# A change to a kernel

A Trainium2 kernel in raw Bass. Each change is traced through the code before it is run; then its result is given, and at the end why.

## The inputs

The reference program's inputs, by name, type and shape:

~~~text
x: float32 [4, 512, 512]
ctx_2048: float32 [4, 512, 512]
mask_BxS2_bk0: bool [4, 512]
L0_attn_in_proj_w: float32 [2320, 512]
L0_attn_out_proj_w: float32 [512, 1024]
L0_attn_D: float32 [16]
L0_attn_dt_bias: float32 [16]
L0_attn_A_log: float32 [16]
L0_attn_bnorm_w: float32 [128]
L0_attn_cnorm_w: float32 [128]
L0_attn_ln_w: float32 [512]
L0_attn_ln_b: float32 [512]
L0_ffn_W_r: float32 [512, 1]
L0_ffn_b_r: float32 [1]
L0_ffn_W1: float32 [512, 2048]
L0_ffn_b1: float32 [2048]
L0_ffn_W2: float32 [2048, 512]
L0_ffn_b2: float32 [512]
L0_ffn_position_ids: int32 [4, 1024]
L0_ffn_cache_position: int32 [1024]
L1_attn_weight_qkv: float32 [768, 512]
L1_attn_weight_proj: float32 [512, 512]
L1_ffn_w1: float32 [1408, 512]
L1_ffn_w2: float32 [512, 1408]
L1_ffn_w3: float32 [1408, 512]
~~~

## The kernel

This version passes the check below. Parts that the changes do not touch are left out, as marked.

~~~python
from contextlib import ExitStack
import numpy as np
import concourse.bass as bass
from concourse import mybir
# ... lines 5 to 16 stand in the diff
TPB = SEQ // P
KD = D // P
EPS = 1e-5
DI, DS, NH, HD = 1024, 128, 16, 64
DPROJ = 2 * DI + 2 * DS + NH
HG = 4
NG = NH // HG
SLOTS = 128
DFF = 2048
KF = DFF // P
WCHUNKS = 3
AH, AKV, AHD = 16, 4, 32
R = AH // AKV
AGS = (R + 2) * AHD
QKV = AKV * AGS
SCALE = float(D) ** -0.5
ASCALE = float(AHD) ** -0.5
HID = 1408
KH = HID // P
ABS, QUARTERS = 8, 4
MAGIC = 1.5 * 2.0 ** 23
FP8_MAX = 448.0
HANDED_ON = {"squared": ("bc_squared", NT), "d_mean": ("bc_turned", NT), "e_mean": ("bcT_ready", NT),
             "f_mean": ("pair_done", NT), "e_normal": ("cb_ready", NT), "f_centred": ("sums_done", NT),
             "f_scale": ("ex_ready", NT), "f_rounded": ("y_skip", NT), "h_scale": ("x_scaled", NT),
             "h_rounded": ("out_done", NT), "h_gain": ("bc_scaled", NT), "v_ready": ("y_done", 2 * NT),
             "q_step": ("y_gated", 2 * NT), "u_mean": ("y_turned", 2 * NT), "v_mean": ("y_added", 2 * NT)}
class Waits:
    def __init__(self, engine, sig):
        self.engine, self.sig, self.seen = engine, sig, {}
    def wait_ge(self, name, count):
        if self.seen.get(name, 0) < count:
            self.engine.wait_ge(self.sig(name), count + HANDED_ON.get(name, (name, 0))[1])
            self.seen[name] = count
class Steps:
    def __init__(self):
        self.n = 0
    def next(self):
        self.n += 1
# ... lines 56 to 60 left out
        self.of, self.let_go = {}, {}
# ... lines 62 to 66 left out
        self.of[key] = self.banks[at]
        long, after = self.held[key[0]]
# ... lines 69 to 73 left out
class Region:
    def __init__(self, nc, start, end):
        self.nc, self.at, self.end = nc, start, end
    def room(self, shape, dt):
        size = SIZE[dt]
# ... lines 79 to 81 left out
    def one(self, name, shape, dt=F32):
        at, self.at = self.at, self.at + self.room(shape, dt)
        assert self.at <= self.end, (name, self.at, self.end)
        return self.nc.alloc_sbuf_tensor_at(name, list(shape), dt, offset=at)
    def ring(self, name, count, shape, dt=F32):
        return [self.one(f"{name}_{n}", shape, dt) for n in range(count)]
def decoder_kernel(nc, x_in, ctx_in, ctxT_in, mask_in, win_in, wout_in, d_in, dtb_in, alog_in, bw_in, cw_in,
                   lnw_in, lnb_in, wr_in, br_in, w1_in, b1_in, w2_in, b2_in, wqkv_in, wproj_in,
                   f1_in, f2_in, f3_in, out):
    with ExitStack() as top:
        signals = {}
        def sig(name):
            name = HANDED_ON.get(name, (name, 0))[0]
            if name not in signals:
                signals[name] = top.enter_context(nc.semaphore(name))
            return signals[name]
# ... lines 98 to 131 left out
        land_at = [ph.at]
        da_hi, da_lo = (ph.ring(n, 4, [P, HG // 2, P], F32R) for n in ("da_hi", "da_lo"))
        land_at.append(ph.at)
        wgt = ph.ring("wgt", NG, [P, HG, P])
        land_at.append(ph.at)
        y = ph.ring("y", 2, [P, DI])
        land_at.append(ph.at)
        yT_hi, yT_lo = ph.one("yT_hi", [P, DI], F32R), ph.one("yT_lo", [P, DI], F32R)
        off = ph.one("off", [P, 512])
        state = ph.one("state", [P, DI])
        land = [Region(nc, at, top_end).one(f"land_{n}", [P, KD * 512]) for n, at in enumerate(land_at)]
        cuts = [(2 * DI, DPROJ), (DI, DI + 512), (DI + 512, 2 * DI), (0, 512), (512, DI)]
        todo = [(win_hi[:, :, a:b], win_lo[:, :, a:b], win_in[:, :, a:b], b - a) for a, b in cuts]
        todo += [(wout_hi[:, a:a + KD, :], wout_lo[:, a:a + KD, :], wout_in[:, a:a + KD, :], D)
                 for a in range(0, DI // P, KD)]
        NP = len(todo)
        lands = [0, 1, 2, 3, 1, 2, 3]
        rounds = [lands[:n].count(lands[n]) for n in range(NP)]
        groups = [(0, 0, 1), (0, 1, TPB)] + [(b, 0, TPB) for b in range(1, BATCH)]
        def group_of(i):
            return min(i, 1) if i < TPB else i // TPB + 1
        def piece_view(n):
            return land[lands[n]][:, 0:KD * todo[n][3]].rearrange("p (k n) -> p k n", k=KD)
        def heads(ap, a, b):
            return ap[:, a:b].unsqueeze(2).broadcast_to([P, b - a, HD])
        def by_head(ap):
            return ap.rearrange("p (h d) -> p h d", d=HD)
        def order_of(m):
            b, c = divmod(m, TPB)
            return 3 * b + c - 1, 3 * b + c
        rt = Region(nc, fixed.at, top_end)
        gathered_hi, gathered_lo = (rt.one(n, [P, KD, BATCH * SLOTS], F32R) for n in ("gathered_hi", "gathered_lo"))
        place_start = rt.at
        place = rt.ring("place", BATCH, [P, SEQ])
        route = rt.ring("route", BATCH, [P, 8, TPB])
        place_end = rt.at
        b1, b2 = rt.one("b1", [P, KF]), rt.one("b2", [P, D])
        spare_end = rt.at
        in_win = (win_end - rt.at) // (KD * SEQ * SIZE[F32])
# ... lines 171 to 179 stand in the diff
        wchunk = [chunk_place.ring(f"wchunk{m}", WCHUNKS, [P, D]) for m in range(2)]
        qtmp_start = chunks_start - 2 * SEQ * SIZE[F32]
        qtmp = Region(nc, qtmp_start, chunks_start).one("qtmp", [P, 2 * SEQ])
        ph = Region(nc, rt.at, qtmp_start)
        ctx = ph.ring("ctx", 2, [P, TPB, D])
        mk = ph.ring("mk", 2, [P, SEQ], U8)
        hide = ph.ring("hide", 2, [P, SEQ])
        wr, br = ph.one("wr", [P, D]), ph.one("br", [P, 1])
        before = ph.one("before", [P, P])
        count = ph.one("count", [P, SLOTS])
        tops = ph.one("tops", [P, BATCH])
        b_mv = ph.ring("b_mv", 2, [P, 8])
        c_mv = ph.ring("c_mv", 2, [P, 8])
        b_squares = ph.one("b_squares", [P, D], BF16)
        b_u, b_uT = ph.ring("b_u", 2, [P, D]), ph.ring("b_uT", 2, [P, D])
        sc = ph.ring("sc", 3, [P, SEQ])
        pT = ph.ring("pT", 2, [P, SEQ])
        sm = ph.ring("sm", 3, [P, 6])
        u3 = ph.ring("u3", 2, [P, TPB, D])
        wrow, spare = ph.one("wrow", [P, SEQ]), ph.one("spare", [P, SEQ])
        pick = ph.one("pick", [P, TPB, SLOTS])
        ph = Region(nc, rt.at, qtmp_start)
        blk_start = ph.at
        half_hi, half_lo = ([ph.ring(f"{n}{m}", 2, [P, D], F32R) for m in range(2)] for n in ("half_hi", "half_lo"))
        c_h = ph.ring("c_h", 2, [P, BATCH * SLOTS])
        hT_hi, hT_lo = (ph.ring(n, 2, [P, BATCH * SLOTS], F32R) for n in ("hT_hi", "hT_lo"))
        stage = ph.one("stage", [P, KD * HID])
        wqkv_start = ph.at
        wqkv = ph.one("wqkv", [P, KD, QKV])
        wqkv_end = ph.at
        absd = ph.one("absd", [P, KD * HID // ABS])
        stages = [first_stage, stage, stage]
        blk_place = Region(nc, blk_start, wqkv_start)
        blk = blk_place.ring("blk", BATCH, [P, D])
        blk_end = blk_place.at
        wqkv_hi = Region(nc, fixed.at, place_start).one("wqkv_hi", [P, KD, QKV], F32R)
        wqkv_lo = Region(nc, wqkv_start, wqkv_end).one("wqkv_lo", [P, KD, QKV], F32R)
        late = [Region(nc, place_start, place_end), Region(nc, blk_start, blk_end)]
        half_start = wqkv_start - KD * HID * SIZE[F32] // 2
        after_ternary = [Region(nc, half_start, wqkv_start)]
        work = [Region(nc, fixed.at + KD * QKV * SIZE[F32R], place_start), Region(nc, place_end, spare_end),
                Region(nc, wqkv_end, qtmp_start), Region(nc, blk_end, half_start), Region(nc, qtmp_start, top_end)]
        wproj = work[3].one("wproj", [P, KD, D])
        def spread(name, number, shape, dt=F32, parts=work):
            made = []
            for k in range(number):
                part = next(p for p in parts if p.end - p.at >= Region.room(p, shape, dt) or p is parts[-1])
                made.append(part.one(f"{name}_{k}", shape, dt))
# ... lines 228 to 244 left out
        g = spread("g", 1, [P, HID], parts=late)[0]
        hqT = spread("hqT", 1, [P, HID], BF16, parts=late)[0]
        f_h = spread("f_h", 1, [P, HID], parts=late)[0]
        fq = spread("fq", 2, [P, D], BF16, parts=late)
        fqT = spread("fqT", 1, [P, D], BF16, parts=after_ternary)[0]
        hq = spread("hq", 2, [P, HID], BF16)
        order = [s * TPB + j for j in range(TPB) for s in range(BATCH)]
        parts = [(0, 512), (512, 1024), (1024, HID)]
# ... lines 253 to 279 left out
        def tensor_program(e):
# ... lines 281 to 430 left out
            def turn_p(i):
                bank = banks.claim(w, ("p", i), "pT_ready", i + 1)
                w.wait_ge("exped", i + 1)
                turn(bank, sc[i % 3], TPB, ident).then_inc(sig("p_turned"), 1)
# ... lines 435 to 450 left out
            def spread_tops(n):
                b, c = divmod(n, TPB)
                if c:
                    return
                w.wait_ge("tops_made", b + 1)
                e.transpose(banks.of["limits", b][:, P:P + KD * KD], tops[0:KD * KD, b:b + 1].broadcast_to([KD * KD, P]),
                            ident[0:KD * KD, 0:KD * KD]).then_inc(sig("limits_turned"), 1)
            def spread_weights(n):
                b, c = divmod(n, TPB)
                if c < TPB - 1:
                    return
                bank = banks.claim(w, ("row", b), "route_kept", 3 * b + 1)
                w.wait_ge("weighed", b + 1)
                for c in range(TPB):
                    made = e.transpose(bank[:, c * P:(c + 1) * P], route[b][:, 2, c:c + 1].broadcast_to([P, P]),
                                       ident[:])
                made.then_inc(sig("route_turn"), 1)
            def positions(n):
                b, c = divmod(n, TPB)
                if c < TPB - 1:
                    return
                bank = banks.claim(w, ("pos", b), "route_step", 7 * b + 6)
                w.wait_ge("consts", 10)
                w.wait_ge("route_step", 7 * b + 5)
                e.matmul(bank[:, 0:TPB], before[:], route[b][:, 4, :], start=True, stop=False)
                e.matmul(bank[:, 0:TPB], ones[:], route[b][:, 5, :], start=False, stop=True).then_inc(
                    sig("route_turn"), 1)
            def gather(n):
                b, c = divmod(n, TPB)
                if c < TPB - 1:
                    return
                bank = banks.claim(w, ("rows", b), "gathered_lo", b + 1)
                w.wait_ge("picked", b + 1)
                for k in range(KD):
                    made = product(bank[:, k * P:(k + 1) * P],
                                   [(u3[b % 2][:, c, k * P:(k + 1) * P], pick[:, c, :]) for c in range(TPB)])
                made.then_inc(sig("route_turn"), 1)
            def turn_pick(n):
                b, c = divmod(n, TPB)
                if c < TPB - 1:
                    return
                bank = banks.claim(w, ("place", b), "route_kept", 3 * b + 3)
# ... lines 493 to 515 stand in the diff
            banks.use([n for n in range(8) if banks.banks[n] not in accs])
            def ffn_up(f):
                bank = banks.claim(w, ("up", f), "hT_hi", f + 1)
                w.wait_ge("gathered_lo", BATCH)
                w.wait_ge("half_lo_0", f + 1)
                hi, lo = half_hi[0][f % 2], half_lo[0][f % 2]
                pairs = []
                for k in range(KD):
                    cols = slice(k * P, (k + 1) * P)
                    pairs += thrice(hi[:, cols], lo[:, cols], gathered_hi[:, k, :], gathered_lo[:, k, :])
                product(bank[:], pairs).then_inc(sig("up_done"), 1)
            def ffn_down(f):
                w.wait_ge("hT_lo", f + 1)
                w.wait_ge("half_lo_1", f + 1)
                for b in range(BATCH):
                    slots = slice(b * SLOTS, (b + 1) * SLOTS)
                    made = product(accs[b][:], thrice(hT_hi[f % 2][:, slots], hT_lo[f % 2][:, slots],
                                                      half_hi[1][f % 2][:], half_lo[1][f % 2][:]),
                                   start=f == 0, stop=f == KF - 1)
                made.then_inc(sig("down_done"), 1)
            def ternary_total(n):
                bank = banks.claim(w, ("total", n), "total_kept", n + 1)
                w.wait_ge("abs_summed", ABS * (n + 1))
                e.matmul(bank[:, 0:ABS], ones[:], abs_sum[:], start=True, stop=True).then_inc(sig("totalled"), 1)
            ffn_up(0)
            for f in range(KF):
                if f in (0, 6, 13):
                    ternary_total((0, 6, 13).index(f))
                if f + 1 < KF:
                    ffn_up(f + 1)
                ffn_down(f)
            def scatter(n):
                i = order[n]
                b, c = divmod(i, TPB)
                bank = banks.claim(w, ("scatter", n), "x_routed", n + 1)
                w.wait_ge("blk_ready", b + 1)
                e.matmul(bank[:], place[b][:, c * P:(c + 1) * P], blk[b][:], start=True, stop=True).then_inc(
                    sig("scattered"), 1)
            def turn_du(n):
# ... lines 555 to 589 left out
            def f_up(n):
                for p, (a, b) in enumerate(parts):
                    bank = banks.claim(w, ("g", n, p), "g_ready", 3 * n + p + 1)
                    w.wait_ge("fq_turned", 16 * n + 16)
                    w.wait_ge("ternary", 3 * QUARTERS)
                    product(bank[:, 0:b - a], [(fqT[:, k * P:(k + 1) * P], f1[:, k, a:b]) for k in range(KD)]
                            ).then_inc(sig("g_done"), 1)
                    bank = banks.claim(w, ("h", n, p), "h_ready", 3 * n + p + 1)
                    product(bank[:, 0:b - a], [(fqT[:, k * P:(k + 1) * P], f3[:, k, a:b]) for k in range(KD)]
                            ).then_inc(sig("h_done"), 1)
            def f_down(n):
                bank = banks.claim(w, ("down", n), "x_done", n + 1)
                w.wait_ge("hq_turned", 16 * n + 16)
                product(bank[:], [(hqT[:, k * P:(k + 1) * P], f2[:, k, :]) for k in range(KH)]).then_inc(
                    sig("f_done"), 1)
            banks.use(range(8))
            for n in range(NT + 5):
                t0, t1, t2, t3, t4, t5 = (n - lag if 0 <= n - lag < NT else None for lag in range(6))
# ... lines 608 to 620 left out
                if t3 is not None:
                    turn_eu(t3)
                if t5 is not None:
                    f_down(t5)
                if t4 is not None:
                    f_up(t4)
        def vector_program(e):
# ... lines 628 to 641 left out
            def normal(i):
# ... lines 643 to 646 left out
                e.tensor_scalar(un[:], x[i][:], a_mv[b % 2][:, c, 0:1], a_rs[b % 2][:, 2, c:c + 1],
                                ALU.subtract, ALU.mult).then_inc(sig("u_ready"), 1)
# ... lines 649 to 656 left out
            def low_uT(i):
                w.wait_ge("uT_hi", i + 1)
                e.tensor_tensor(a_uT_lo[i % 2][:].rearrange("p k n -> p (k n)"), un[:],
                                a_uT_hi[i % 2][:].bitcast(F32).rearrange("p k n -> p (k n)"),
                                ALU.subtract).then_inc(sig("uT_lo"), 1)
            def low_piece(n):
                w.wait_ge("win_hi", n + 1)
                hi, lo, _, _ = todo[n]
                e.tensor_tensor(lo, piece_view(n), hi.bitcast(F32), ALU.subtract).then_inc(sig("win_lo"), 1)
# ... lines 666 to 728 left out
            def gate_y(m, n):
# ... lines 730 to 735 left out
                part = y[m % 2][:, cols]
                e.tensor_tensor(part, part, banks.of["y", m, n][:], ALU.add).then_inc(sig("y_added"), 1)
                w.wait_ge("z_ready", 2 * m + 2)
                w.wait_ge("y_added", 2 * m + n + 1)
                e.tensor_tensor(part, part, zs[m % 2][:, cols], ALU.mult).then_inc(sig("y_gated"), 1)
            def gate_z(i, n):
                part = zs[i % 2][:, n * 512:(n + 1) * 512]
                w.wait_ge("z_tanh", 2 * i + n + 1)
                e.scalar_tensor_tensor(out=part, in0=part, scalar=1.0, in1=banks.of["proj_z", i, 3 + n][:],
# ... lines 745 to 754 left out
            def add_state(m):
# ... lines 756 to 759 left out
                for n in range(2):
                    bank, part = banks.of["state", m, n], state[:, n * 512:(n + 1) * 512]
                    w.wait_ge("state_done", 2 * si + n + 1)
                    if c:
                        w.wait_ge("state_decayed", 2 * b + c)
                        e.tensor_tensor(part, part, bank[:], ALU.add).then_inc(sig("state_ready"), 1)
                    else:
                        if b:
                            w.wait_ge("off_done", 6 * b)
                        e.tensor_copy(part, bank[:]).then_inc(sig("state_ready"), 1)
            def low_yT(k, n):
                cols = slice(n * 512, (n + 1) * 512)
                w.wait_ge("yT_hi", 2 * k + n + 1)
                e.tensor_tensor(yT_lo[:, cols], banks.of["yT", k, n][:], yT_hi[:, cols].bitcast(F32),
                                ALU.subtract).then_inc(sig("yT_lo"), 1)
# ... lines 775 to 856 left out
            def to_fp8(val, tmp, done, n):
# ... lines 858 to 867 left out
                e.tensor_tensor(val, val, tmp, ALU.subtract).then_inc(sig(done), 1)
# ... lines 869 to 950 left out
            def low_gathered(n):
                b, c = divmod(n, TPB)
                if c < TPB - 1:
                    return
                slots = slice(b * SLOTS, (b + 1) * SLOTS)
                w.wait_ge("route_kept", 3 * b + 2)
                e.tensor_tensor(gathered_lo[:, :, slots], banks.of["rows", b][:].rearrange("p (k s) -> p k s", k=KD),
                                gathered_hi[:, :, slots].bitcast(F32), ALU.subtract).then_inc(sig("gathered_lo"), 1)
# ... lines 959 to 973 left out
            def memory_scales(n):
                b, c = divmod(n, TPB)
                if c:
                    return
                _, safe, inv, deq = (bscale[:, b, n, :] for n in range(4))
                w.wait_ge("limits_turned", 2 * b + 2)
                e.tensor_scalar(safe, banks.of["limits", b][:, P:P + KD * KD], 1e-6, None, ALU.max).then_inc(
                    sig("scale_step"), 1)
                w.wait_ge("scale_step", 3 * b + 1)
                e.tensor_scalar(deq, safe, 1.0 / FP8_MAX, None, ALU.mult)
                e.reciprocal(inv, safe).then_inc(sig("scale_step"), 1)
                w.wait_ge("scale_step", 3 * b + 2)
                e.tensor_scalar(inv, inv, FP8_MAX, None, ALU.mult).then_inc(sig("scale_step"), 1)
            def memory_magic(b, n):
                part = wq[:, b].rearrange("p k n -> p (k n)")[:, n * 2 * SEQ:(n + 1) * 2 * SEQ]
                w.wait_ge("q_step", 4 * (2 * b + n) + 1)
                e.tensor_scalar(qtmp[:].bitcast(U32), part.bitcast(U32), 0x7F800000, None, ALU.bitwise_and).then_inc(
                    sig("vector_step"), 1)
                w.wait_ge("vector_step", own.next())
                e.tensor_scalar(qtmp[:], qtmp[:], 2.0 ** -6, 1.5 * 2.0 ** 20, ALU.max, ALU.mult).then_inc(
                    sig("fp8_magic"), 1)
            def quantise(n, half):
                b, c = divmod(n, TPB)
                if c == TPB - 1 and b < BATCH - 1:
                    memory_magic(b, half)
            w.wait_ge("x_mixed", NT)
            def low_half(m, f):
                w.wait_ge(f"half_hi_{m}", f + 1)
                e.tensor_tensor(half_lo[m][f % 2][:], wchunk[m][f % WCHUNKS][:], half_hi[m][f % 2][:].bitcast(F32),
                                ALU.subtract).then_inc(sig(f"half_lo_{m}"), 1)
            def ternary_scale(n):
                w.wait_ge("totalled", n + 1)
                e.tensor_reduce(fs[:, 4 * n + 3:4 * n + 4], banks.of["total", n][:, 0:ABS], AX.X, ALU.add).then_inc(
                    sig("total_kept"), 1)
                w.wait_ge("total_kept", n + 1)
                e.tensor_scalar(fs[:, 4 * n + 1:4 * n + 2], fs[:, 4 * n + 3:4 * n + 4], 1.0 / (D * HID), EPS,
                                ALU.mult, ALU.max).then_inc(sig("vector_step"), 1)
                w.wait_ge("vector_step", own.next())
                e.reciprocal(fs[:, 4 * n + 2:4 * n + 3], fs[:, 4 * n + 1:4 * n + 2]).then_inc(sig("vector_step"), 1)
                w.wait_ge("vector_step", own.next())
            def ternary_part(n, q):
                cols = slice(q * KD * HID // QUARTERS, (q + 1) * KD * HID // QUARTERS)
                part = stages[n][:, cols]
                dst = (f1, f3, f2)[n][:].rearrange("p a b -> p (a b)")[:, cols]
                w.wait_ge("vector_step", own.n)
                e.tensor_scalar(part, part, fs[:, 4 * n + 2:4 * n + 3], 1.0, ALU.mult, ALU.min).then_inc(
                    sig("vector_step"), 1)
                w.wait_ge("vector_step", own.next())
                e.tensor_scalar(part, part, -1.0, MAGIC, ALU.max, ALU.add).then_inc(sig("vector_step"), 1)
# ... lines 1023 to 1039 stand in the diff
                    weigh(t4)
# ... lines 1041 to 1061 stand in the diff
                                ALU.subtract).then_inc(sig("hT_lo"), 1)
            def low_qkv(n):
                cols = slice(n * KD // 2, (n + 1) * KD // 2)
                w.wait_ge("wqkv_hi", n + 1)
                e.tensor_tensor(wqkv_lo[:, cols, :], wqkv[:, cols, :], wqkv_hi[:, cols, :].bitcast(F32),
                                ALU.subtract).then_inc(sig("wqkv_lo"), 1)
            for f in range(KF):
                low_h(f)
                if f + 1 < KF:
                    low_half(1, f + 1)
                if f + 2 < KF:
                    low_half(0, f + 2)
                if f in (4, 6):
                    memory_magic(BATCH - 1, f // 2 - 2)
                if f in (0, 7, 14):
                    ternary_scale((0, 7, 14).index(f))
                for n, first in enumerate((0, 7, 14)):
                    if first <= f < first + QUARTERS:
                        ternary_part(n, f - first)
            w.wait_ge("small_loaded", 144)
            w.wait_ge("down_done", KF)
            for b in range(BATCH):
                e.tensor_tensor(blk[b][:], banks.of["acc", b][:], b2[:], ALU.add).then_inc(sig("blk_ready"), 1)
            low_qkv(0)
            low_qkv(1)
            def add_routed(n):
                i = order[n]
                b, c = divmod(i, TPB)
                w.wait_ge("x_kept", i + 1)
                w.wait_ge("scattered", n + 1)
                e.scalar_tensor_tensor(out=x[i][:], in0=banks.of["scatter", n][:], scalar=route[b][:, 2, c:c + 1],
                                       in1=x[i][:], op0=ALU.mult, op1=ALU.add,
                                       accum_out=d_sum[:, n:n + 1]).then_inc(sig("x_routed"), 1)
            def low_du(n):
                w.wait_ge("uT_hi", 2 * NT + n + 1)
                e.tensor_tensor(d_uT_lo[:], banks.of["du", n][:], d_uT_hi[:].bitcast(F32), ALU.subtract).then_inc(
                    sig("uT_lo"), 1)
            def attend_scores(n):
                s = n % BATCH
# ... lines 1101 to 1104 left out
            def attend_softmax(n):
# ... lines 1106 to 1119 left out
                e.tensor_tensor(by_key(low), by_key(raw), top_.unsqueeze(1).broadcast_to([P, s + 1, AH]),
                                ALU.subtract).then_inc(sig("at_step"), 1)
# ... lines 1122 to 1183 left out
            def f_quantise(n):
# ... lines 1185 to 1189 left out
                e.tensor_scalar(fq[n % 2][:], fu[:], MAGIC, 127.0, ALU.subtract, ALU.min).then_inc(
# ... lines 1191 to 1206 left out
            def h_quantise(n):
# ... lines 1208 to 1210 left out
                e.tensor_scalar(hq[n % 2][:], f_h[:], MAGIC, 127.0, ALU.subtract, ALU.min).then_inc(
# ... lines 1212 to 1220 left out
            for n in range(NT + 5):
                t0, t1, t2, t3, t4, t5 = (n - lag if 0 <= n - lag < NT else None for lag in range(6))
                if t5 is not None:
                    f_gate(t5, 2)
# ... lines 1225 to 1228 left out
                if t5 is not None:
                    h_scale(t5)
                if t4 is not None:
                    add_to_x(t4, "e", "crossed", d_mv[2][t4 % 2], "f", "x_crossed")
                if t5 is not None:
                    h_quantise(t5)
                if t3 is not None:
                    e_fp8(t3)
# ... lines 1237 to 1253 left out
                if t5 is not None:
                    add_down(t5)
# ... lines 1256 to 1263 left out
        def scalar_program(e):
# ... lines 1265 to 1400 left out
            def square_v(i):
                square_rows(i, "v", c_mv[i % 2])
# ... lines 1403 to 1421 left out
            def exp_scores(i):
                s = sm[i % 3]
                w.wait_ge("bias_ready", i + 1)
                e.activation(sc[i % 3][:], sc[i % 3][:], ACT.Exp, bias=s[:, 1:2], scale=SCALE,
                             accum_out=s[:, 3:4]).then_inc(sig("exped"), 1)
            def keep_pT(i):
                w.wait_ge("p_turned", i + 1)
                if i >= 2:
                    w.wait_ge("recalled", i - 1)
                e.activation(pT[i % 2][:], banks.of["p", i][:], ACT.Copy).then_inc(sig("pT_ready"), 1)
# ... lines 1432 to 1436 left out
                if b:
                    w.wait_ge("route_step", 7 * (b - 1) + 1)
                e.activation(wrow[:], banks.of["row", b][:], ACT.Copy).then_inc(sig("route_kept"), 1)
            def high_gathered(n):
                b, c = divmod(n, TPB)
                if c < TPB - 1:
                    return
                w.wait_ge("route_turn", 4 * b + 3)
                e.activation(gathered_hi[:, :, b * SLOTS:(b + 1) * SLOTS],
                             banks.of["rows", b][:].rearrange("p (k s) -> p k s", k=KD), ACT.Copy).then_inc(
                    sig("route_kept"), 1)
            def keep_place(n):
                b, c = divmod(n, TPB)
                if c < TPB - 1:
                    return
                w.wait_ge("route_turn", 4 * b + 4)
                e.activation(place[b][:], banks.of["place", b][:], ACT.Copy).then_inc(sig("route_kept"), 1)
            def high_half(m, f):
                w.wait_ge(f"wchunk_loaded_{f % WCHUNKS}", 32 * (f // WCHUNKS + 1))
                if f >= 2:
                    w.wait_ge(("up_done", "down_done")[m], f - 1)
                else:
                    w.wait_ge("recalled", NT)
                e.activation(half_hi[m][f % 2][:], wchunk[m][f % WCHUNKS][:], ACT.Copy).then_inc(
                    sig(f"half_hi_{m}"), 1)
            def sum_abs(n, part):
                cols = slice(part * KD * HID // ABS, (part + 1) * KD * HID // ABS)
                w.wait_ge(f"stage_loaded_{part // (ABS // 2)}", 16 * (n + 1))
                if n:
                    w.wait_ge("totalled", n)
                    w.wait_ge("abs_summed", ABS * n + part)
                elif part:
                    w.wait_ge("abs_summed", part)
                e.activation((absd if n else first_absd)[:], stages[n][:, cols], ACT.Abs,
                             accum_out=abs_sum[:, part:part + 1]).then_inc(sig("abs_summed"), 1)
            def sum_first(n):
                if n >= NT - ABS:
                    sum_abs(0, n + ABS - NT)
# ... lines 1475 to 1507 stand in the diff
                if f >= 2:
                    w.wait_ge("hT_lo", f - 1)
                    w.wait_ge("down_done", f - 1)
                for dst in (c_h[f % 2], hT_hi[f % 2]):
                    made = e.activation(dst[:], banks.of["up", f][:], ACT.Gelu_apprx_tanh, bias=b1[:, f:f + 1])
                made.then_inc(sig("hT_hi"), 1)
            def keep_x(i):
                b, c = divmod(i, TPB)
                w.wait_ge("kept_ready", 4 * b + 4)
                e.activation(x[i][:], x[i][:], ACT.Identity, bias=route[b][:, 0, c:c + 1],
                             scale=route[b][:, 1, c:c + 1]).then_inc(sig("x_kept"), 1)
            w.wait_ge("gathered_lo", BATCH)
            w.wait_ge("route_kept", 3 * BATCH)
            for f in range(KF):
                gelu(f)
                if f + 1 < KF:
                    high_half(1, f + 1)
                if f + 2 < KF:
                    high_half(0, f + 2)
                keep_x(f)
                for n, first in ((1, 2), (2, 10)):
                    for part in range(3 * (f - first), min(3 * (f - first) + 3, ABS)):
                        if part >= 0:
                            sum_abs(n, part)
            w.wait_ge("w_loaded", 16)
            w.wait_ge("up_done", KF)
            for n in range(2):
                cols = slice(n * KD // 2, (n + 1) * KD // 2)
                e.activation(wqkv_hi[:, cols, :], wqkv[:, cols, :], ACT.Copy).then_inc(sig("wqkv_hi"), 1)
            def high_du(n):
                w.wait_ge("u_turned", 2 * NT + n + 1)
                if n:
                    w.wait_ge("qkv_done", 2 * n)
                e.activation(d_uT_hi[:], banks.of["du", n][:], ACT.Copy).then_inc(sig("uT_hi"), 1)
            def keep_qkv(n, h):
                if n >= 5:
                    w.wait_ge("pv_ready", PVS[TPB * ((n - 5) // TPB) + TPB])
                    w.wait_ge("prod_even", TPB * ((n - 5) // TPB) + TPB)
# ... lines 1546 to 1591 left out
            def e_normal(n):
                w.wait_ge("e_rstd", 3 * n + 3)
                w.wait_ge("ternary", 3 * QUARTERS)
# ... lines 1595 to 1597 left out
            def f_round(n):
                w.wait_ge("f_scale", n + 1)
                e.activation(fu[:], fu[:], ACT.Copy, bias=MAGIC, scale=fm[n % 3][:, 3:4]).then_inc(
                    sig("f_rounded"), 1)
            def h_round(n):
                w.wait_ge("h_scale", n + 1)
                e.activation(f_h[:], f_h[:], ACT.Copy, bias=MAGIC, scale=fm[n % 3][:, 9:10]).then_inc(
                    sig("h_rounded"), 1)
            w.wait_ge("blk_ready", BATCH)
            w.wait_ge("ternary", 3 * QUARTERS - 2)
            w.wait_ge("q_step", 8 * BATCH)
            for n in range(NT + 5):
                t0, t1, t2, t3, t4, t5 = (n - lag if 0 <= n - lag < NT else None for lag in range(6))
                if t5 is not None:
                    silu(t5, 2)
# ... lines 1613 to 1616 left out
                if t5 is not None:
                    h_round(t5)
# ... lines 1619 to 1634 left out
                if t3 is not None:
                    keep_eT(t3)
# ... lines 1637 to 1642 left out
        def gpsimd_program(e):
# ... lines 1644 to 1681 left out
            def decay_logs(i):
# ... lines 1683 to 1689 left out
                e.tensor_tensor(da, da, lg, ALU.subtract).then_inc(sig("dt_step"), 1)
# ... lines 1691 to 1696 left out
                e.tensor_tensor(low, da, dth[i % 2][:].bitcast(F32), ALU.subtract).then_inc(sig("dt_step"), 1)
# ... lines 1698 to 1805 left out
                b, c = divmod(n, TPB)
                if c:
                    return
                w.wait_ge(f"mask_loaded_{b % 2}", 16 * (b // 2 + 1))
                if b >= 2:
                    w.wait_ge("masked", TPB * (b - 1))
                e.tensor_scalar(hide[b % 2][:], mk[b % 2][:], -1.0, 1e30, ALU.add, ALU.mult).then_inc(
                    sig("hidden"), 1)
            def by_block(b, n, scale):
                part = wq[:, b].rearrange("p k n -> p (k n)")[:, n * 2 * SEQ:(n + 1) * 2 * SEQ]
                return part.rearrange("p (g n) -> p g n", n=P), bscale[:, b, scale, n * 2 * KD:(n + 1) * 2 * KD] \
                    .unsqueeze(2).broadcast_to([P, 2 * KD, P])
            def scale_up(b, n):
                view, scale = by_block(b, n, 2)
                w.wait_ge("scale_step", 3 * b + 3)
                w.wait_ge("scored", TPB * b + TPB)
                e.tensor_tensor(view, view, scale, ALU.mult).then_inc(sig("q_step"), 1)
            def half_memory(b, n):
                return wq[:, b].rearrange("p k n -> p (k n)")[:, n * 2 * SEQ:(n + 1) * 2 * SEQ]
            def round_add(b, n):
                w.wait_ge("fp8_magic", 2 * b + n + 1)
                e.tensor_tensor(half_memory(b, n), half_memory(b, n), qtmp[:], ALU.add).then_inc(sig("q_step"), 1)
            def round_off(b, n):
                w.wait_ge("q_step", 4 * (2 * b + n) + 2)
                e.tensor_tensor(half_memory(b, n), half_memory(b, n), qtmp[:], ALU.subtract).then_inc(
                    sig("q_step"), 1)
            def scale_down(b, n):
                view, scale = by_block(b, n, 3)
                w.wait_ge("q_step", 4 * (2 * b + n) + 3)
                e.tensor_tensor(view, view, scale, ALU.mult).then_inc(sig("q_step"), 1)
            def quantise(step, n, half):
                b, c = divmod(n, TPB)
                if c == TPB - 1 and b < BATCH - 1:
                    step(b, half)
            w.wait_ge("x_mixed", NT)
            diagonal(before[:], 1.0, ALU.is_gt, 1, -1, 0.0, "consts", 8)
            e.iota(count[:], [[1, SLOTS]], base=0, channel_multiplier=0,
                   allow_small_or_imprecise_dtypes=True).then_inc(sig("consts"), 1)
            for n in range(NT + 7):
# ... lines 1845 to 1867 stand in the diff
                    quantise(round_off, t6, 1)
                    quantise(scale_down, t6, 1)
                if t7 is not None:
                    keep_factors(t7)
            for half in range(2):
                for step in (scale_up, round_add, round_off, scale_down):
                    step(BATCH - 1, half)
            def attend_odd(n):
                s = n % BATCH
                w.wait_ge("qkv_ready", 2 * n + 2)
                if n:
                    w.wait_ge("at_step", 6 * (n - 1) + 1)
                for t in range(1, s + 1, 2):
                    e.tensor_tensor(grouped(prod[:, t, :]), q_of(n), shared(n - s + t, R * AHD), ALU.mult).then_inc(
                        sig("prod_odd"), 1)
            def weights(n, t):
                return at[:, 0, t * AH:(t + 1) * AH].rearrange("p (g r) -> p g r", g=AKV).unsqueeze(3) \
                    .broadcast_to([P, AKV, R, AHD])
            def attend_begin(n):
                w.wait_ge("at_step", 6 * n + 6)
                if n >= 2:
                    w.wait_ge("o_turned", n - 1)
                e.tensor_tensor(grouped(o[n % 2][:]), shared(n - n % BATCH, (R + 1) * AHD), weights(n, 0),
                                ALU.mult).then_inc(sig("o_begun"), 1)
            def attend_part(n, t):
                if t > n % BATCH:
                    return
                turn = PVS[n] + t - 1
                w.wait_ge("at_step", 6 * n + 6)
                if turn >= 2:
                    w.wait_ge(*pv_added[turn - 2])
                e.tensor_tensor(grouped(pv[turn % 2][:]), shared(n - n % BATCH + t, (R + 1) * AHD), weights(n, t),
                                ALU.mult).then_inc(sig("pv_ready"), 1)
            def attend_last(n):
                if n % BATCH < BATCH - 1:
                    return
                w.wait_ge("pv_ready", PVS[n] + 3)
                w.wait_ge("o_added", ADDS[n] + 2)
# ... lines 1906 to 1946 left out
            w.wait_ge("ternary", 3 * QUARTERS - 2)
            for n in range(NT + 5):
                t0, t1, t2, t3, t4, t5 = (n - lag if 0 <= n - lag < NT else None for lag in range(6))
# ... lines 1950 to 1952 left out
                if t5 is not None:
                    h_gain(t5)
# ... lines 1955 to 1959 left out
                if t3 is not None:
                    scale_eu(t3, 2, "e_fp8", t3 + 1, "eu_ready")
# ... lines 1962 to 1977 left out
        def sync_program(e):
# ... lines 1979 to 2006 left out
            def load_stage(n, half):
                cols = slice(half * KD * HID // 2, (half + 1) * KD * HID // 2)
                if n == 1:
                    w.wait_ge("route_kept", 3 * BATCH)
                if n == 2:
                    w.wait_ge("ternary", QUARTERS + (half + 1) * QUARTERS // 2)
# ... lines 2013 to 2016 left out
            for dst, src in ((lnw, lnw_in), (lnb, lnb_in)):
                e.dma_start(dst[:], src).then_inc(sig("ln_loaded"), 16)
# ... lines 2019 to 2022 left out
            for dst, src in ((dtb, dtb_in), (nega, alog_in), (dvec, d_in)):
                e.dma_start(dst[:], src.broadcast_to([P, NH])).then_inc(sig("small_loaded"), 16)
            for dst, src in ((bw, bw_in), (cw, cw_in)):
                e.dma_start(dst[:], src).then_inc(sig("small_loaded"), 16)
# ... lines 2027 to 2054 left out
            w.wait_ge("ternary", 3 * QUARTERS - 2)
# ... lines 2056 to 2083 left out
def kernel(**inputs):
# ... lines 2085 to 2093 left out
    laid = {
# ... lines 2095 to 2115 left out
        "f1": turned(g["L1_ffn_w1"], KD).reshape(P, KD * HID),
        "f2": turned(g["L1_ffn_w2"], KH).reshape(P, KH * D),
        "f3": turned(g["L1_ffn_w3"], KD).reshape(P, KD * HID),
# ... lines 2119 to 2129 left out
~~~

## The check

Each version is built for the chip and then run in the instruction-level simulator with its race detector on. The run must end, and the outputs must be finite and agree with the reference within bounds. A version can fail by a data race, a semaphore race, a deadlock, NaN or inf, wrong values, a read of memory that it has not written, or a refusal by the build. The simulator fills memory that was never written with NaN and refuses most reads of bytes that still belong to an earlier tile. The race detector takes semaphore waits and drains, with what follows from them, as order. Queue order serves between TensorE's matmuls and transposes, except in the row-tile case below; on another engine it does not order a compute instruction's write after an earlier compute instruction's read, whatever the distance. It also counts as data races, when nothing orders them, two engines on one PSUM bank and 32-partition quadrant, reads included; two matmuls from different row tiles of one tiling mode into one bank and quadrant; and two Pool instructions in which different Q7 cores both read or both write the same 16 partitions, the cores being counted from each operand's start partition. A wait on an engine's compute instruction covers its earlier compute instructions. Most reads of SBUF or PSUM bytes last written under another tensor's name are refused, padding included.

## Change 1, to the kernel above

~~~diff
--- before.py
+++ after.py
@@ -5,12 +5,13 @@
 F32 = mybir.dt.float32
 F32R = mybir.dt.float32r
 BF16 = mybir.dt.bfloat16
+F8 = mybir.dt.float8e4
 U32 = mybir.dt.uint32
 U8 = mybir.dt.uint8
 ALU = mybir.AluOpType
 ACT = mybir.ActivationFunctionType
 AX = mybir.AxisListType
-SIZE = {F32: 4, F32R: 4, BF16: 2, U8: 1}
+SIZE = {F32: 4, F32R: 4, BF16: 2, U8: 1, F8: 1}
 P = 128
 BATCH, SEQ, D = 4, 512, 512
 NT = BATCH * SEQ // P
@@ -171,9 +172,9 @@
         wq = rt.one("wq", [P, BATCH, KD, SEQ])
         bscale = rt.one("bscale", [P, BATCH, 4, KD * KD])
         first_absd = Region(nc, rt.at, top_end).one("first_absd", [P, KD * HID // ABS])
-        f1 = rt.one("f1", [P, KD, HID], BF16)
+        f1 = rt.one("f1", [P, KD, HID], F8)
         first_stage = Region(nc, rt.at, top_end).one("first_stage", [P, KD * HID])
-        f3, f2 = rt.one("f3", [P, KD, HID], BF16), rt.one("f2", [P, KH, D], BF16)
+        f3, f2 = rt.one("f3", [P, KD, HID], F8), rt.one("f2", [P, KH, D], F8)
         fs, abs_sum = rt.one("fs", [P, 12]), rt.one("abs_sum", [P, 8])
         chunks_start = top_end - 2 * WCHUNKS * D * SIZE[F32]
         chunk_place = Region(nc, chunks_start, top_end)
@@ -493,23 +494,23 @@
                 turn(bank, pick[:].rearrange("p c s -> p (c s)"), TPB, ident).then_inc(sig("route_turn"), 1)
             for n in range(NT + 7):
                 t0, t1, t2, t3, t4, t5, t6, t7 = (n - lag if 0 <= n - lag < NT else None for lag in range(8))
+                if t3 is not None:
+                    turn_p(t3)
                 if t2 is not None:
                     scores(t2)
                     turn_limits(t2)
-                if t3 is not None:
-                    spread_tops(t3)
+                if t6 is not None:
+                    gather(t6)
                 if t1 is not None:
                     turn_u(t1)
                 if t3 is not None:
                     recall(t3)
-                if t4 is not None:
-                    spread_weights(t4)
+                if t2 is not None:
+                    spread_tops(t2)
                 if t7 is not None:
                     turn_pick(t7)
-                if t6 is not None:
-                    gather(t6)
-                if t2 is not None:
-                    turn_p(t2)
+                if t4 is not None:
+                    spread_weights(t4)
                 if t5 is not None:
                     positions(t5)
             accs = [banks.claim(w, ("acc", b), "blk_ready", b + 1) for b in range(BATCH)]
@@ -1023,17 +1024,17 @@
                 w.wait_ge("vector_step", own.next())
                 if n:
                     w.wait_ge("ternary", QUARTERS)
-                e.tensor_scalar(dst, part, MAGIC, None, ALU.subtract).then_inc(sig("ternary"), 1)
+                e.tensor_scalar(dst, part, MAGIC, None, ALU.subtract, saturate=False).then_inc(sig("ternary"), 1)
             for n in range(NT + 7):
                 t0, t1, t2, t3, t4, t5, t6, t7 = (n - lag if 0 <= n - lag < NT else None for lag in range(8))
-                if t7 is not None:
-                    low_gathered(t7)
                 if t5 is not None:
                     select(t5)
                 if t4 is not None:
                     quantise(t4, 0)
                 if t6 is not None:
                     quantise(t6, 1)
+                if n == NT + 4:
+                    low_half(0, 0)
                 if t2 is not None:
                     mask_scores(t2)
                 if t4 is not None:
@@ -1041,21 +1042,21 @@
                     weights_done(t4)
                 if t2 is not None:
                     memory_tops(t2)
+                if t3 is not None:
+                    memory_scales(t3)
                 if t1 is not None:
                     memory_limits(t1)
                 if t3 is not None:
-                    memory_scales(t3)
-                if t3 is not None:
                     add_recalled(t3)
-                if n == NT + 4:
-                    low_half(0, 0)
-                    low_half(1, 0)
                 if t2 is not None:
                     invert_sum(t2)
                 if t5 is not None:
                     pick_slots(t5)
+                if t6 is not None:
+                    low_gathered(t6)
                 if n == NT + 4:
                     low_half(0, 1)
+                    low_half(1, 0)
             def low_h(f):
                 w.wait_ge("hT_hi", f + 1)
                 e.tensor_tensor(hT_lo[f % 2][:], c_h[f % 2][:], hT_hi[f % 2][:].bitcast(F32),
@@ -1475,33 +1476,34 @@
             w.wait_ge("x_mixed", NT)
             for n in range(NT + 7):
                 t0, t1, t2, t3, t4, t5, t6, t7 = (n - lag if 0 <= n - lag < NT else None for lag in range(8))
-                if t3 is not None:
-                    keep_pT(t3)
-                if t4 is not None:
-                    square_v(t4)
                 if t0 is not None:
                     square_u(t0)
                 if t4 is not None:
+                    square_v(t4)
+                if t2 is not None:
+                    exp_scores(t2)
+                if t4 is not None:
                     normal_v(t4)
+                if n == NT + 4:
+                    high_half(0, 0)
                 if t6 is not None:
                     sum_first(t6)
-                if t2 is not None:
-                    exp_scores(t2)
                 if t1 is not None:
                     keep_uT(t1)
-                if n == NT + 4:
-                    high_half(0, 0)
-                    high_half(1, 0)
                 if t0 is not None:
                     normal_u(t0)
+                if n == NT + 4:
+                    high_half(0, 1)
                 if t4 is not None:
                     keep_row(t4)
                 if t6 is not None:
                     high_gathered(t6)
                 if t7 is not None:
                     keep_place(t7)
+                if t2 is not None:
+                    keep_pT(t2)
                 if n == NT + 4:
-                    high_half(0, 1)
+                    high_half(1, 0)
             def gelu(f):
                 w.wait_ge("small_loaded", 144)
                 w.wait_ge("up_done", f + 1)
@@ -1845,23 +1847,23 @@
                 t0, t1, t2, t3, t4, t5, t6, t7 = (n - lag if 0 <= n - lag < NT else None for lag in range(8))
                 if t4 is not None:
                     mean_v(t4)
+                if t6 is not None:
+                    quantise(scale_up, t6, 1)
                 if t0 is not None:
                     mean_u(t0)
                 if t1 is not None:
                     hide_masked(t1)
                 if t4 is not None:
                     quantise(round_add, t4, 0)
-                if t4 is not None:
                     deviation_v(t4)
-                    quantise(round_off, t4, 0)
                 if t3 is not None:
                     quantise(scale_up, t3, 0)
+                if t4 is not None:
+                    quantise(round_off, t4, 0)
                 if t0 is not None:
                     deviation_u(t0)
                 if t6 is not None:
                     quantise(round_add, t6, 1)
-                if t5 is not None:
-                    quantise(scale_up, t5, 1)
                 if t4 is not None:
                     quantise(scale_down, t4, 0)
                 if t6 is not None:
~~~

### Trace

1. Hunks in order.
- Imports: adds `F8` (float8e4) and `SIZE[F8] = 1`.
- Layout: `f1`, `f3`, `f2` go from BF16 to F8. `first_stage` is laid at the address after `f1`, and `f3`, `f2`, `fs`, `abs_sum` and later names follow from that same address.
- Tensor loop: `turn_p` moves from t2 to t3 and to the head, `gather` moves up, `spread_tops` goes from t3 to t2, and `spread_weights` goes late. PSUM banks are claimed in another order.
- Vector: `saturate=False` on the write to `dst`. `low_gathered` goes from t7 to t6, `memory_scales` moves before `memory_limits`, and the `low_half` calls are reordered.
- Scalar: `exp_scores` moves up, `keep_pT` goes from t3 to t2 at the end, and the `high_half` calls are reordered.
- Pool: `scale_up` of half 1 goes from t5 to t6, and `round_off` of half 0 goes after `scale_up(t3, 0)`.

2. Does the new order of `turn_p` and `keep_pT` close a cycle? For i = 0, Scalar runs `exp_scores(0)` in trip 2, then at the end of trip 2 waits `p_turned >= 1`. Tensor issues `turn_p(0)` at the head of its trip 3, after its trip 2: `scores(0)`, `turn_limits(0)`, `turn_u(1)`, `spread_tops(0)`. Those need `uT` of 0 (Scalar trip 1), `u` of 1 (Scalar trip 1) and `tops_made` (Vector trip 2, `memory_tops(0)`). None of them needs Scalar trip 3. `recall(0)` follows in Tensor trip 3 and needs `pT_ready` 1, which `keep_pT(0)` gives. Middle trip n = 9: Scalar's `keep_pT(7)` waits for Tensor's trip 10 head. Tensor trip 9 holds `gather(3)`, which needs `picked` 1. `pick_slots(t5)` gives it in Vector trip 8. Last: `turn_p(15)` at trip 18, `keep_pT(15)` at Scalar trip 17. No cycle appears from printed lines.

3. Does `low_gathered(t6)` wait on something later? It needs `route_kept >= 3b + 2`. For b = 0, Scalar gives 1 from `keep_row` in trip 7 and 2 from `high_gathered` in trip 9. `keep_place` gives 3 in trip 10, before `keep_row` of b = 1 in trip 11. Tensor's `gather(3)` is in trip 9, ahead of `spread_weights`. The count has one meaning, and Vector trip 9 can finish.

4. Pool's `q_step` for b = 0: `scale_up(0, 0)` in trip 6 gives 1. Trip 7 gives 2 (`round_add`), 3 (`round_off`) and 4 (`scale_down`). In trip 9 half 1 gives 5, from the new `scale_up` place. Vector's `memory_magic(0, 1)` waits for 5 in trip 9, and Pool reaches that before the `round_add` which needs `fp8_magic` 2. In trip 7 `scale_up(t3, 0)` has c = 0 and does nothing. This closes.

5. `high_half(0, 1)` moves before `high_half(1, 0)`. Each signals its own `half_hi_{m}`, and for f < 2 waits `recalled` NT. Tensor's last recall is in trip 18, and these stand in trip 20. Vector's `low_half(0, 0)` waits for `half_hi_0` 1, `low_half(0, 1)` for 2, and `low_half(1, 0)` for `half_hi_1` 1. All are met in Scalar's order.

6. F8 values. `dst` receives `part - MAGIC`, with `part` clamped to [-1, 1] and rounded, so only -1, 0 and 1. float8e4 holds these exactly, with or without saturation. `product` pairs BF16 `fqT` with F8 `f1`. The Trainium skill does not forbid a bf16 operand beside an fp8 one. Values are no concern here.

7. Now the space. `KD = 4`, `HID = 1408`, `KH = 11`. Before: `f3` was 4·1408·2 = 11264 bytes and `f2` was 11·512·2 = 11264, together 22528. `first_stage` is `[P, KD * HID]` in F32: 5632·4 = 22528 bytes. So it lay exactly over `f3` and `f2`. Now `f3` is 5632 bytes and `f2` 5632, together 11264. Let X be the address after `f1`. `first_stage` still covers X to X+22528, while `fs` (48 bytes) starts at X+11264, then `abs_sum` (32 bytes), and then `ph = Region(nc, rt.at, qtmp_start)` begins with `ctx`, two of 4·512·4 = 8192 bytes. `first_absd` (2816 bytes) still fits in `f1` (5632). So `first_stage`'s upper half covers `fs`, `abs_sum`, all of `ctx_0` and part of `ctx_1`. The `first_stage` Region takes no space from `rt`, and its assert tests only `top_end`, so nothing printed refuses this.

8. Are these bytes alive together? `sum_first` calls `sum_abs(0, part)` for t6 = 8 to 15, trips 14 to 21. For part 0 the only load wait is `stage_loaded_0 >= 16`. Its `accum_out=abs_sum[:, 0:1]` writes near X+11312, which is inside the columns from 2816 on, those of half 1 of `first_stage`. That half is written by `load_stage(0, 1)`, whose completion is `stage_loaded_1`, and Scalar waits for it only at part 4 (`part // (ABS // 2)` = 1). The Trainium skill's DMA page says that DMAs on one queue are not ordered by the queue, only by completion semaphores. So the DMA write of half 1 and Scalar's write of `abs_sum` column 0 touch the same bytes, and part 0 does not wait for `stage_loaded_1`.

9. `ctx` as well. `ctx` belongs to this routing phase; its loads and uses are in left-out lines, as is the placing of `load_stage(0, ...)`. The stage must be in by trip 14 for half 0 and by trip 18 for half 1. The context for batch 3 sits in `ctx[1]` and recalls 12 to 15 run in trips 15 to 18. No wait was ever needed between the two, so their DMAs and reads very probably overlap too, even before `abs_sum` is touched.

10. What would follow if timing were kind? Part 4 reads columns 2816 to 3519 of `first_stage`, which hold `abs_sum` bytes last written under that name by parts 0 to 3. That is a refused read on every schedule. The sum over weights would be wrong as well.

11. Weighing. The reordered loops close. The halved `f3` and `f2` no longer cover `first_stage`, which spills over live `fs`, `abs_sum` and `ctx`. The first thing met should be an unordered pair on those bytes: a stage DMA against a context DMA or read. A read under another tensor's name is second, possibly first if the context is read after an ordered stage load. The forecast is a data race.

Verdict before the run: it fails with a data race (chance of passing: 3 in 100).

### Result

The version failed with a data race.

~~~text
RaceCondition: Single-core race (core 0)
WRITE(first_stage_148) without proper synchronization with prior op WRITE(ctx_0_160) that updates ctx_loaded_0 to 16, but this WRITE only waited on ctx_loaded_0 >= 0. Both are SDMA packets (numbered per (queue, engine) ring, over the whole run, in the order their producers registered them): prior is packets on HWDGE queue of SP (qSPDynamicHW) engines 0,1,2,3,4,5,6,7,8,9,10,11,12,13,14,15 (#32 on engine 0); current is packets on HWDGE queue of SP (qSPDynamicHW) engines 0,1,2,3,4,5,6,7,8,9,10,11,12,13,14,15 (#47 on engine 0): same ring (engine 0), but no packet from #32 up to (not including) #47 [cut]
Prior Instruction I-12589 :  SP DMACopy out=[dt.float32@ctx_0_160_set:[[2048, 128], [1, 2048]]] in=[dt.float32@ctx_in_set:[[2048, 128], [1, 2048]]] queue=qSPDynamicHW mode=Copy oob_is_err=True cce_op=AluOpType.bypass single_packet=False ant_dge_precooked=True  update:S[ctx_loaded_0]+=16
Current Instruction I-12604 :  SP DMACopy out=[dt.float32@first_stage_148_set+2816:[[5632, 128], [1, 2816]]] in=[dt.float32@f1_in_set+2816:[[5632, 128], [1, 2816]]] queue=qSPDynamicHW mode=Copy oob_is_err=True cce_op=AluOpType.bypass single_packet=False ant_dge_precooked=True  update:S[stage_loaded_1]+=16
~~~

## Trying a fix

Steps 7 and 9 hold: current I-12604 writes columns 2816 on of `first_stage_148`, prior I-12589 writes `ctx_0_160`; the message is cut after "#47". A repair can reserve all 22528 stage bytes before `fs`, so `abs_sum` and `ctx` clear too; a DMA wait would not.

~~~diff
--- before.py
+++ after.py
@@ -174,6 +174,8 @@
         first_absd = Region(nc, rt.at, top_end).one("first_absd", [P, KD * HID // ABS])
         f1 = rt.one("f1", [P, KD, HID], F8)
-        first_stage = Region(nc, rt.at, top_end).one("first_stage", [P, KD * HID])
+        stage_place = Region(nc, rt.at, top_end)
+        first_stage = stage_place.one("first_stage", [P, KD * HID])
         f3, f2 = rt.one("f3", [P, KD, HID], F8), rt.one("f2", [P, KH, D], F8)
+        rt.at = max(rt.at, stage_place.at)
         fs, abs_sum = rt.one("fs", [P, 12]), rt.one("abs_sum", [P, 8])
         chunks_start = top_end - 2 * WCHUNKS * D * SIZE[F32]
~~~

`fs`, `abs_sum` and `ctx` now begin after `first_stage`, so none of them shares its bytes. The weights stay F8, and the layout is still 5632 bytes shorter than before the change, so room is no concern. `work[2]` grows by those 5632 bytes, and `spread` may move late tensors into it. That placement, and faults in the reordered loops that this race hid, are the remaining risks; the traced counts close. Chance of passing: 77 in 100.

The patched version passed the check.

The run confirms in the simulator that no faulting overlap is left; the patched version was not run on a chip. The patch cures the fault: `rt` now passes the stage before `fs`. It gives up 11264 of the 16896 bytes that F8 freed, a gap after `f2` that later names could fill. The F8 weights and reordered loops stay. The forecast that `spread` may move late tensors rests on left-out lines.

## Why change 1 failed

A tensor made through a fresh `Region(nc, rt.at, top_end)` takes no room from `rt`. In BF16, `f3` and `f2` filled exactly the extent of `first_stage`, and that alone kept the next names off its live bytes. The Trainium skill's page "DMA: Bandwidth & Descriptors" says that the same queue does not order the writes of two DMAs; only the completion semaphore does.

A chip would be harmed: context and stage data, and `abs_sum`, share live bytes whichever DMA lands last.

The trace in hindsight. Step 7 decided it; step 9 named the kind of pair reported as very probable while the load order stood in left-out lines, and the result settles that doubt. No run showed the refused read of step 10; the patched version does not have it, since `abs_sum` now lies past the stage. Steps 2 to 6, on the reordered loops and F8 values, are borne out by the patched version in the simulator.

To carry over. When a tensor shrinks, by its dtype or its shape, look for another tensor laid at the same cursor without advancing it, and add up in bytes whether the names that used to cover it still do.
